# Threshold that selects between the windowed and the full-width build of the relation matrix

A Trainium2 kernel in raw Bass, reviewed for correctness before it was run.

## The reference

~~~python
import numpy as np
import jax
import jax.numpy as jnp
def _softmax(x, axis=-1):
    return jax.nn.softmax(x, axis=axis)
def _gelu(x):
    return jax.nn.gelu(x, approximate=True)
def _silu(x):
    return jax.nn.silu(x)
def _sigmoid(x):
    return jax.nn.sigmoid(x)
def _layernorm(x, axis=-1, eps=1e-05):
    m = jnp.mean(x, axis=axis, keepdims=True)
    v = jnp.var(x, axis=axis, keepdims=True)
    return (x - m) / jnp.sqrt(v + eps)
def _scatter_add(tgt, idx, src, axis=0):
    return tgt.at[idx].add(src)
def _segment_sum(src, seg, n):
    return jax.ops.segment_sum(src, seg, n)
kernel_name = 'mk_gnn_ffn_d2_gnn_r32_11a4a8'
def setup_inputs(seed: int=0):
    np.random.seed(seed)
    _w = jnp.asarray
    def _rec_inputs():
        import jax
        import jax.numpy as jnp
        _gk = jax.random.key(seed)
        x = -0.0002928 + 1 * jax.random.normal(jax.random.fold_in(_gk, 1), (256, 512), jnp.float32)
        _s = jax.random.randint(jax.random.fold_in(_gk, 2), (4096,), 0, 256, jnp.int32)
        _d = jax.random.randint(jax.random.fold_in(_gk, 3), (4096,), 0, 256, jnp.int32)
        _loop = jnp.arange(256, dtype=jnp.int32)
        src = jnp.concatenate([_s, _d, _loop])
        dst = jnp.concatenate([_d, _s, _loop])
        _o = jnp.argsort(dst, stable=True)
        src = src[_o]
        dst = dst[_o]
        edge_type_4 = jax.random.randint(jax.random.fold_in(_gk, 12), (8448,), 0, 4, jnp.int32)
        edge_weight = jax.random.uniform(jax.random.fold_in(_gk, 13), (8448,), jnp.float32, 0.0, 0.999995)
        return (x, src, dst, edge_type_4, edge_weight)
    x, src, dst, edge_type_4, edge_weight = _rec_inputs()
    def _L0_gnn_setup():
        import jax, jax.numpy as jnp
        import numpy as np
        N = 256
        D = 512
        E = 8192
        STEPS = 3
        key = jax.random.key(seed)
        k1, k2, k3 = jax.random.split(key, 3)
        x = jax.random.normal(k1, (N, D), dtype=jnp.float32)
        edge_index = jax.random.randint(k2, (2, E), 0, N, dtype=jnp.int32)
        W = jax.random.normal(k3, (D, D), dtype=jnp.float32) / np.sqrt(D)
        b = jnp.zeros((D,), dtype=jnp.float32)
        diffusion_weights = jnp.ones((STEPS + 1,), dtype=jnp.float32) / (STEPS + 1)
        return {'x': x, 'edge_index': edge_index, 'W': W, 'b': b, 'diffusion_weights': diffusion_weights}
    _L0_gnn_all = _L0_gnn_setup()
    _L0_gnn_in = {k: v for k, v in _L0_gnn_all.items() if k in ('W', 'b', 'diffusion_weights')}
    del _L0_gnn_all
    def _L0_ffn_setup():
        import jax, jax.numpy as jnp
        import numpy as np
        B, S, D, H, E = (4, 64, 512, 8, 8)
        FF = 4 * D
        HD = D // H
        EPS = 1e-05
        def _layernorm(x, g, b):
            mu = jnp.mean(x, axis=-1, keepdims=True)
            var = jnp.mean((x - mu) ** 2, axis=-1, keepdims=True)
            return (x - mu) * jax.lax.rsqrt(var + EPS) * g + b
        key = jax.random.key(seed)
        ks = jax.random.split(key, 16)
        s = 0.02
        return {'x': jax.random.normal(ks[0], (B, S, D), dtype=jnp.float32), 'ln1_g': jnp.ones((D,), jnp.float32), 'ln1_b': jnp.zeros((D,), jnp.float32), 'Wq': jax.random.normal(ks[1], (D, D), jnp.float32) * s, 'bq': jnp.zeros((D,), jnp.float32), 'Wk': jax.random.normal(ks[2], (D, D), jnp.float32) * s, 'bk': jnp.zeros((D,), jnp.float32), 'Wv': jax.random.normal(ks[3], (D, D), jnp.float32) * s, 'bv': jnp.zeros((D,), jnp.float32), 'Wo': jax.random.normal(ks[4], (D, D), jnp.float32) * s, 'bo': jnp.zeros((D,), jnp.float32), 'gate_W': jax.random.normal(ks[5], (D, E), jnp.float32) * s, 'gate_b': jnp.zeros((E,), jnp.float32), 'W1': jax.random.normal(ks[6], (E, D, FF), jnp.float32) * s, 'b1': jnp.zeros((E, FF), jnp.float32), 'W2': jax.random.normal(ks[7], (E, FF, D), jnp.float32) * s, 'b2': jnp.zeros((E, D), jnp.float32)}
    _L0_ffn_all = _L0_ffn_setup()
    _L0_ffn_in = {k: v for k, v in _L0_ffn_all.items() if k in ('ln1_g', 'ln1_b', 'Wq', 'bq', 'Wk', 'bk', 'Wv', 'bv', 'Wo', 'bo', 'gate_W', 'gate_b', 'W1', 'b1', 'W2', 'b2')}
    del _L0_ffn_all
    def _L1_gnn_setup():
        import jax, jax.numpy as jnp
        import numpy as np
        DIM = 512
        NUM_REL = 4
        N_NODES = 50000
        N_EDGES = 5000
        def _layer_norm(x, g, b, eps=1e-05):
            mu = jnp.mean(x, axis=-1, keepdims=True)
            var = jnp.mean((x - mu) ** 2, axis=-1, keepdims=True)
            return (x - mu) * jax.lax.rsqrt(var + eps) * g + b
        key = jax.random.key(seed)
        ks = jax.random.split(key, 16)
        s = 1.0 / np.sqrt(DIM)
        inp = {'x': jax.random.normal(ks[0], (N_NODES, DIM), jnp.float32), 'edge_index': jax.random.randint(ks[1], (2, N_EDGES), 0, N_NODES, jnp.int32), 'edge_type': jax.random.randint(ks[2], (N_EDGES,), 0, NUM_REL, jnp.int32), 'edge_weight': jax.random.uniform(ks[3], (N_EDGES,), jnp.float32), 'W_self': jax.random.uniform(ks[4], (DIM, DIM), jnp.float32, -s, s), 'b_self': jnp.zeros((DIM,), jnp.float32), 'W_rel': jax.random.uniform(ks[5], (NUM_REL, DIM, DIM), jnp.float32, -s, s), 'b_rel': jnp.zeros((NUM_REL, DIM), jnp.float32), 'ln1_g': jnp.ones((DIM,), jnp.float32), 'ln1_b': jnp.zeros((DIM,), jnp.float32), 'ln2_g': jnp.ones((DIM,), jnp.float32), 'ln2_b': jnp.zeros((DIM,), jnp.float32), 'W_ffn1': jax.random.uniform(ks[6], (DIM, 2 * DIM), jnp.float32, -s, s), 'b_ffn1': jnp.zeros((2 * DIM,), jnp.float32), 'W_ffn2': jax.random.uniform(ks[7], (2 * DIM, DIM), jnp.float32, -1.0 / np.sqrt(2 * DIM), 1.0 / np.sqrt(2 * DIM)), 'b_ffn2': jnp.zeros((DIM,), jnp.float32)}
        return inp
    _L1_gnn_all = _L1_gnn_setup()
    _L1_gnn_in = {k: v for k, v in _L1_gnn_all.items() if k in ('W_self', 'b_self', 'W_rel', 'b_rel', 'ln1_g', 'ln1_b', 'ln2_g', 'ln2_b', 'W_ffn1', 'b_ffn1', 'W_ffn2', 'b_ffn2')}
    del _L1_gnn_all
    def _L1_ffn_setup():
        import jax, jax.numpy as jnp
        import numpy as np
        MARK_AX = 0
        OP_MUL = 1
        OPCODE_BASE = 2
        ALU_LO, ALU_HI = (64, 80)
        AX_CARRY_LO, AX_CARRY_HI = (96, 112)
        OUTPUT_LO, OUTPUT_HI = (128, 144)
        NIB_A, NIB_B, RESULT, OP_START = (0, 1, 2, 3)
        GE_DIM = 160
        N_POS = 8
        N_LAYERS = 7
        OPCODE = 27
        def _decode_nibble(x16):
            return jnp.argmax(x16 > 0.5, axis=-1).astype(x16.dtype)
        key = jax.random.key(seed)
        k1, k2, k3 = jax.random.split(key, 3)
        x_bd = jax.random.uniform(k1, (4, 256, 512), dtype=jnp.float32)
        W = jax.random.normal(k2, (N_LAYERS, GE_DIM, GE_DIM), dtype=jnp.float32) * 0.05
        b = jax.random.normal(k3, (N_LAYERS, GE_DIM), dtype=jnp.float32) * 0.01
        return {'x_bd': x_bd, 'W': W, 'b': b}
    _L1_ffn_all = _L1_ffn_setup()
    _L1_ffn_in = {k: v for k, v in _L1_ffn_all.items() if k in ('W', 'b')}
    del _L1_ffn_all
    return {'x': x, 'src': src, 'dst': dst, 'edge_type_4': edge_type_4, 'edge_weight': edge_weight, 'L0_gnn_W': _L0_gnn_in['W'], 'L0_gnn_b': _L0_gnn_in['b'], 'L0_gnn_diffusion_weights': _L0_gnn_in['diffusion_weights'], 'L0_ffn_ln1_g': _L0_ffn_in['ln1_g'], 'L0_ffn_ln1_b': _L0_ffn_in['ln1_b'], 'L0_ffn_Wq': _L0_ffn_in['Wq'], 'L0_ffn_bq': _L0_ffn_in['bq'], 'L0_ffn_Wk': _L0_ffn_in['Wk'], 'L0_ffn_bk': _L0_ffn_in['bk'], 'L0_ffn_Wv': _L0_ffn_in['Wv'], 'L0_ffn_bv': _L0_ffn_in['bv'], 'L0_ffn_Wo': _L0_ffn_in['Wo'], 'L0_ffn_bo': _L0_ffn_in['bo'], 'L0_ffn_gate_W': _L0_ffn_in['gate_W'], 'L0_ffn_gate_b': _L0_ffn_in['gate_b'], 'L0_ffn_W1': _L0_ffn_in['W1'], 'L0_ffn_b1': _L0_ffn_in['b1'], 'L0_ffn_W2': _L0_ffn_in['W2'], 'L0_ffn_b2': _L0_ffn_in['b2'], 'L1_gnn_W_self': _L1_gnn_in['W_self'], 'L1_gnn_b_self': _L1_gnn_in['b_self'], 'L1_gnn_W_rel': _L1_gnn_in['W_rel'], 'L1_gnn_b_rel': _L1_gnn_in['b_rel'], 'L1_gnn_ln1_g': _L1_gnn_in['ln1_g'], 'L1_gnn_ln1_b': _L1_gnn_in['ln1_b'], 'L1_gnn_ln2_g': _L1_gnn_in['ln2_g'], 'L1_gnn_ln2_b': _L1_gnn_in['ln2_b'], 'L1_gnn_W_ffn1': _L1_gnn_in['W_ffn1'], 'L1_gnn_b_ffn1': _L1_gnn_in['b_ffn1'], 'L1_gnn_W_ffn2': _L1_gnn_in['W_ffn2'], 'L1_gnn_b_ffn2': _L1_gnn_in['b_ffn2'], 'L1_ffn_W': _L1_ffn_in['W'], 'L1_ffn_b': _L1_ffn_in['b']}
def reference(x, src, dst, edge_type_4, edge_weight, L0_gnn_W, L0_gnn_b, L0_gnn_diffusion_weights, L0_ffn_ln1_g, L0_ffn_ln1_b, L0_ffn_Wq, L0_ffn_bq, L0_ffn_Wk, L0_ffn_bk, L0_ffn_Wv, L0_ffn_bv, L0_ffn_Wo, L0_ffn_bo, L0_ffn_gate_W, L0_ffn_gate_b, L0_ffn_W1, L0_ffn_b1, L0_ffn_W2, L0_ffn_b2, L1_gnn_W_self, L1_gnn_b_self, L1_gnn_W_rel, L1_gnn_b_rel, L1_gnn_ln1_g, L1_gnn_ln1_b, L1_gnn_ln2_g, L1_gnn_ln2_b, L1_gnn_W_ffn1, L1_gnn_b_ffn1, L1_gnn_W_ffn2, L1_gnn_b_ffn2, L1_ffn_W, L1_ffn_b):
    import jax
    import jax.numpy as jnp
    def _L0_gnn_ref(x, edge_index, W, b, diffusion_weights):
        import jax, jax.numpy as jnp
        import numpy as np
        N = 256
        D = 512
        E = 8192
        STEPS = 3
        h = x @ W + b
        row, col = (edge_index[0], edge_index[1])
        adj = jnp.zeros((N, N), dtype=h.dtype)
        adj = adj.at[row, col].set(1.0)
        adj = adj.at[col, row].set(1.0)
        adj = adj + jnp.eye(N, dtype=h.dtype)
        row_sum = adj.sum(axis=1, keepdims=True)
        adj = adj / jnp.maximum(row_sum, 1.0)
        out = diffusion_weights[0] * h
        cur = h
        for i in range(STEPS):
            cur = adj @ cur
            out = out + diffusion_weights[i + 1] * cur
        return jax.nn.relu(out)
    def _L0_ffn_ref(x, ln1_g, ln1_b, Wq, bq, Wk, bk, Wv, bv, Wo, bo, gate_W, gate_b, W1, b1, W2, b2):
        import jax, jax.numpy as jnp
        import numpy as np
        B, S, D, H, E = (4, 64, 512, 8, 8)
        FF = 4 * D
        HD = D // H
        EPS = 1e-05
        def _layernorm(x, g, b):
            mu = jnp.mean(x, axis=-1, keepdims=True)
            var = jnp.mean((x - mu) ** 2, axis=-1, keepdims=True)
            return (x - mu) * jax.lax.rsqrt(var + EPS) * g + b
        b, s, d = x.shape
        q = (x @ Wq + bq).reshape(b, s, H, HD)
        k = (x @ Wk + bk).reshape(b, s, H, HD)
        v = (x @ Wv + bv).reshape(b, s, H, HD)
        scores = jnp.einsum('bqhd,bkhd->bhqk', q, k) / jnp.sqrt(jnp.float32(HD))
        attn = jax.nn.softmax(scores, axis=-1)
        o = jnp.einsum('bhqk,bkhd->bqhd', attn, v).reshape(b, s, d) @ Wo + bo
        h = _layernorm(x + o, ln1_g, ln1_b)
        t = h.reshape(b * s, d)
        probs = jax.nn.softmax(t @ gate_W + gate_b, axis=-1)
        idx = jnp.argmax(probs, axis=-1)
        gw = jnp.max(probs, axis=-1)
        hid = jax.nn.gelu(jnp.einsum('nd,edf->enf', t, W1) + b1[:, None, :])
        out_all = jnp.einsum('enf,efd->end', hid, W2) + b2[:, None, :]
        onehot = jax.nn.one_hot(idx, E, dtype=t.dtype)
        out = jnp.einsum('ne,end->nd', onehot, out_all)
        out = out * gw[:, None]
        return out.reshape(b, s, d)
    def _L1_gnn_ref(x, edge_index, edge_type, edge_weight, W_self, b_self, W_rel, b_rel, ln1_g, ln1_b, ln2_g, ln2_b, W_ffn1, b_ffn1, W_ffn2, b_ffn2):
        import jax, jax.numpy as jnp
        import numpy as np
        DIM = 512
        NUM_REL = 4
        N_NODES = 50000
        N_EDGES = 5000
        def _layer_norm(x, g, b, eps=1e-05):
            mu = jnp.mean(x, axis=-1, keepdims=True)
            var = jnp.mean((x - mu) ** 2, axis=-1, keepdims=True)
            return (x - mu) * jax.lax.rsqrt(var + eps) * g + b
        n = x.shape[0]
        src, dst = (edge_index[0], edge_index[1])
        xs = x[src]
        total_msg = jnp.zeros_like(xs)
        for r in range(NUM_REL):
            w_r = jnp.where(edge_type == r, edge_weight, 0.0)
            total_msg = total_msg + (xs @ W_rel[r] + b_rel[r]) * w_r[:, None]
        agg = jax.ops.segment_sum(total_msg, dst, num_segments=n)
        deg = jax.ops.segment_sum(edge_weight, dst, num_segments=n)
        agg = agg / jnp.maximum(deg, 1.0)[:, None]
        h = x @ W_self + b_self + agg
        x1 = _layer_norm(x + h, ln1_g, ln1_b)
        ffn = jax.nn.gelu(x1 @ W_ffn1 + b_ffn1, approximate=False) @ W_ffn2 + b_ffn2
        out = _layer_norm(x1 + ffn, ln2_g, ln2_b)
        return out
    def _L1_ffn_ref(x_bd, W, b):
        import jax, jax.numpy as jnp
        import numpy as np
        MARK_AX = 0
        OP_MUL = 1
        OPCODE_BASE = 2
        ALU_LO, ALU_HI = (64, 80)
        AX_CARRY_LO, AX_CARRY_HI = (96, 112)
        OUTPUT_LO, OUTPUT_HI = (128, 144)
        NIB_A, NIB_B, RESULT, OP_START = (0, 1, 2, 3)
        GE_DIM = 160
        N_POS = 8
        N_LAYERS = 7
        OPCODE = 27
        def _decode_nibble(x16):
            return jnp.argmax(x16 > 0.5, axis=-1).astype(x16.dtype)
        B, S, D = x_bd.shape
        mask = (x_bd[..., MARK_AX] >= 0.5) & (x_bd[..., OP_MUL] >= 0.5)
        a_lo = _decode_nibble(x_bd[..., ALU_LO:ALU_LO + 16])
        a_hi = _decode_nibble(x_bd[..., ALU_HI:ALU_HI + 16])
        b_lo = _decode_nibble(x_bd[..., AX_CARRY_LO:AX_CARRY_LO + 16])
        b_hi = _decode_nibble(x_bd[..., AX_CARRY_HI:AX_CARRY_HI + 16])
        op_val = x_bd[..., OPCODE_BASE + OPCODE]
        x_ge = jnp.zeros((B, S, N_POS, GE_DIM), dtype=x_bd.dtype)
        x_ge = x_ge.at[..., 0, NIB_A].set(a_lo)
        x_ge = x_ge.at[..., 1, NIB_A].set(a_hi)
        x_ge = x_ge.at[..., 0, NIB_B].set(b_lo)
        x_ge = x_ge.at[..., 1, NIB_B].set(b_hi)
        x_ge = x_ge.at[..., :, OP_START + OPCODE].set(op_val[..., None])
        h = x_ge
        for i in range(N_LAYERS):
            h = jnp.einsum('bspd,ed->bspe', h, W[i]) + b[i]
            if i < N_LAYERS - 1:
                h = jax.nn.relu(h)
        res_lo = jnp.clip(jnp.round(h[..., 0, RESULT]), 0, 15).astype(jnp.int32)
        res_hi = jnp.clip(jnp.round(h[..., 1, RESULT]), 0, 15).astype(jnp.int32)
        m = mask[..., None].astype(x_bd.dtype)
        add_lo = 2.0 * jax.nn.one_hot(res_lo, 16, dtype=x_bd.dtype) * m
        add_hi = 2.0 * jax.nn.one_hot(res_hi, 16, dtype=x_bd.dtype) * m
        out = x_bd.at[..., OUTPUT_LO:OUTPUT_LO + 16].add(add_lo)
        out = out.at[..., OUTPUT_HI:OUTPUT_HI + 16].add(add_hi)
        return out
    edge_index = jnp.stack([src, dst])
    x = x + _L0_gnn_ref(_layernorm(x, axis=-1), edge_index, L0_gnn_W, L0_gnn_b, L0_gnn_diffusion_weights)
    x = x + _L0_ffn_ref(_layernorm(x, axis=-1)[None], L0_ffn_ln1_g, L0_ffn_ln1_b, L0_ffn_Wq, L0_ffn_bq, L0_ffn_Wk, L0_ffn_bk, L0_ffn_Wv, L0_ffn_bv, L0_ffn_Wo, L0_ffn_bo, L0_ffn_gate_W, L0_ffn_gate_b, L0_ffn_W1, L0_ffn_b1, L0_ffn_W2, L0_ffn_b2)[0]
    x = x + _L1_gnn_ref(_layernorm(x, axis=-1), edge_index, edge_type_4, edge_weight, L1_gnn_W_self, L1_gnn_b_self, L1_gnn_W_rel, L1_gnn_b_rel, L1_gnn_ln1_g, L1_gnn_ln1_b, L1_gnn_ln2_g, L1_gnn_ln2_b, L1_gnn_W_ffn1, L1_gnn_b_ffn1, L1_gnn_W_ffn2, L1_gnn_b_ffn2)
    x = x + _L1_ffn_ref(_layernorm(x, axis=-1)[None], L1_ffn_W, L1_ffn_b)[0]
    return x
_drawn_inputs = setup_inputs
def setup_inputs(seed=0):
    import zlib
    import numpy as np
    out = dict(_drawn_inputs(seed))
    spreads = {'L0_gnn_b': (0.0, 0.1),
     'L0_gnn_diffusion_weights': (0.25, 0.6),
     'L0_ffn_ln1_g': (1.0, 0.2),
     'L0_ffn_ln1_b': (0.0, 0.454),
     'L0_ffn_bq': (0.0, 0.8),
     'L0_ffn_bk': (0.0, 2.0),
     'L0_ffn_bv': (0.0, 0.671),
     'L0_ffn_bo': (0.0, 2.0),
     'L0_ffn_gate_b': (0.0, 0.1),
     'L0_ffn_b1': (0.0, 0.593),
     'L0_ffn_b2': (0.0, 0.326),
     'L1_gnn_b_self': (0.0, 0.1),
     'L1_gnn_b_rel': (0.0, 0.337),
     'L1_gnn_ln1_g': (1.0, 0.2),
     'L1_gnn_ln1_b': (0.0, 0.1),
     'L1_gnn_ln2_g': (1.0, 0.2),
     'L1_gnn_ln2_b': (0.0, 0.1),
     'L1_gnn_b_ffn1': (0.0, 0.444),
     'L1_gnn_b_ffn2': (0.0, 0.1)}
    factors = {'L0_ffn_Wq': 8.0, 'L0_ffn_Wk': 8.0, 'L0_ffn_Wv': 6.588, 'L0_ffn_Wo': 4.341}
    for name, (base, spread) in spreads.items():
        noise = np.random.default_rng([zlib.crc32(name.encode()), seed]).standard_normal(out[name].shape)
        drawn = base * np.exp(spread * noise) if base else spread * noise
        out[name] = jnp.asarray(drawn.astype(out[name].dtype))
    for name, factor in factors.items():
        out[name] = (out[name] * factor).astype(out[name].dtype)
    return out
~~~

## The kernel before

This version passed the check below.

Parts that the change does not touch are left out, as marked.

~~~python
from contextlib import ExitStack
import numpy as np
import concourse.bass as bass
from concourse import mybir
ALU = mybir.AluOpType
ACT = mybir.ActivationFunctionType
F32 = mybir.dt.float32
BF16 = mybir.dt.bfloat16
F16 = mybir.dt.float16
I32 = mybir.dt.int32
AX_X = mybir.AxisListType.X
ds = bass.ds
P = 128
N = 256
D = 512
NT = N // P
KD = D // P
H, HD = 8, 64
NE, FF = 8, 2048
NF = FF // P
R = 4
F2 = 2 * D
NF2 = F2 // P
EDGES = 8448
CH = EDGES // P
GC = 3
GX = NE - 2
CX = CH // GX
GROUPS = [(c, min(GC, CX - c)) for c in range(0, CX, GC)]
GPE = len(GROUPS)
NG = GX * GPE
WD = 32
NW = N // WD
UNROLL = 6
WIDTHS = (128, 256)
GE, GL = 160, 7
GA, GB = P, GE - P
OPCODE = 27
RESULT = 2
EPS = 1e-5
ROUND = 12582912.0
SLOT = 4096
V_BQ, V_BK, V_BF1, V_GA, V_GB = 0, 4, 8, 16, 22
NV = 28
RA_BV, RA_BO, RA_G, RA_B = range(4)
RB_G1, RB_B1, RB_G2, RB_B2, RB_BF2 = range(5)
M_GATE, M_DW, M_B6 = 0, 8, 12
NM = 16
def build(nc, a):
    with ExitStack() as ctx:
        def sb(name, shape, dt=F32):
            return ctx.enter_context(nc.sbuf_tensor(name, shape, dt))
        def sem(name):
            return ctx.enter_context(nc.semaphore(name))
        ps = ctx.enter_context(nc.psum_tensor("ps", [P, 8, 512], F32))
# ... lines 56 to 77 left out
        span = sb("span", [CH, 2])
        winf = sb("winf", [1, 4, NG])
        key = sb("key", [P, CH])
        gatew = sb("gatew", [P, KD, NE])
# ... lines 82 to 90 left out
        cnt = sb("cnt", [1, 2 * NE], I32)
        win = sb("win", [1, NG + 1], I32)
        nib = sb("nib", [P, NT, 4, 16])
        nibm = sb("nibm", [P, NT, 4])
# ... lines 95 to 106 left out
        KW = KD * D
# ... lines 108 to 110 left out
        B = view(s7, 0, (NT, N))
        S = view(s7, 512, (NT, N))
        A = view(s7, 1024, (NT, N))
        AT = view(s7, 1536, (NT, N))
        A2T = view(s7, 2048, (NT, N))
        PT = view(s7, 2560, (NT, N))
# ... lines 117 to 126 left out
        srcoh = [view(rowsAf, b * GC * N, (GC, N)) for b in range(2)]
        relrhs = [view(rowsAf, 2 * GC * N, (GC, WD * R)), view(pre, free + 1024, (GC, WD * R))]
        edge_i = s6[:, 0:3 * CH].bitcast(I32).rearrange("p (a c) -> p a c", a=3)
        degt = xn[:, 0, 0:N]
# ... lines 131 to 138 left out
        GWA = view(ring[:, 5, :], 0, (GL, GE))
        GWB = view(ring[:, 5, :], GL * GE, (GL, GE))
        GW0 = ring[0:3, 5, 2 * GL * GE:2 * GL * GE + GE]
        UT = view(pre, 0, (KD, R, N))
# ... lines 143 to 178 left out
        dstf_ready = sem("dstf_ready")
        dstt_done, span_ready, spant_done, win_ready = map(sem, ("dstt_done", "span_ready", "spant_done", "win_ready"))
        group_built, group_done, group_added = map(sem, ("group_built", "group_done", "group_added"))
        deg_done, rel_ready = sem("deg_done"), sem("rel_ready")
# ... lines 183 to 192 left out
        HB = 2
# ... lines 194 to 282 left out
        CONSTS = 8
# ... lines 284 to 332 left out
        def _(pe):
# ... lines 334 to 477 left out
            pe.wait_ge(permt_ready, 1)
            pe.wait_ge(win_ready, 1)
            pe.wait_ge(cnt_ready, 1)
            pe.wait_ge(zeroed, 1)
            def group(e, m):
# ... lines 483 to 486 left out
                for t in range(NT):
                    for c in range(size):
                        ins = mm(ps[:, HB + b, t * WD * R:(t + 1) * WD * R], srcoh[b][:, c, t * P:(t + 1) * P],
                                 relrhs[b][:, c, :], start=c == 0, stop=c == size - 1)
                ins.then_inc(group_done, 1)
            def hidden(i, s, e, off, w, groups):
                for f in range(NF):
                    half, fi = divmod(f, NF // 2)
                    q = 4 * s + half
                    if fi == 0:
                        pe.wait_ge(slot_in[q], 16 * i + 16)
                    if f >= HB:
                        pe.wait_ge(hid_ready, e * NF + f - HB + 1)
                    w1 = ring[:, q, :].rearrange("p (k n) -> p k n", k=KD)
                    for k in range(KD):
                        ins = mm(ps[:, f % HB, 0:w], w1[:, k, fi * P:(fi + 1) * P], sortT[:, k, ds(off, w)],
                                 start=k == 0, stop=k == KD - 1)
                    ins.then_inc(h_done, 1)
                    if groups and (f + 1) % (NF // GPE) == 0:
                        group(e, f // (NF // GPE))
            def output(i, s, e, w):
                for f in range(NF):
                    half, fi = divmod(f, NF // 2)
                    q = 4 * s + 2 + half
                    if fi == 0:
                        pe.wait_ge(slot_in[q], 16 * i + 16)
                    if f == 0:
                        pe.wait_ge(outs_ready, e + 1)
                    pe.wait_ge(hid_ready, e * NF + f + 1)
                    w2 = ring[:, q, :].rearrange("p (f n) -> p f n", f=NF // 2)
                    for j in range(KD):
                        ins = mm(ps[:, 4 + j, 0:w], w2[:, fi, j * P:(j + 1) * P], hidT[:, f, 0:w],
                                 start=f == 0, stop=f == NF - 1)
                    if f == NF // 2 - 1:
                        ins.then_inc(half_done, 1)
                    if f == NF - 1:
                        ins.then_inc(e2_done, 1)
            def expert(i, s, groups, between=None):
                e = 2 * i + s
                off = pe.value_load(cnt[0:1, ds(e, 1)], min_val=0, max_val=N)
                n = pe.value_load(cnt[0:1, ds(NE + e, 1)], min_val=0, max_val=N)
                by_width(pe, n, lambda w: hidden(i, s, e, off, w, groups))
                if between is not None:
                    between()
                by_width(pe, n, lambda w: output(i, s, e, w))
            def degrees():
                for c in range(2):
                    for t in range(NT):
                        ins = mm(ps[:, HB + c, :], ones[:], rel[:, t, c * 512:(c + 1) * 512], start=t == 0, stop=t == NT - 1)
                ins.then_inc(deg_done, 1)
            with pe.Fori(0, GX // 2) as i:
                for s in range(2):
                    expert(i, s, groups=True)
            wide = pe.value_load(win[0:1, NG:NG + 1], min_val=0, max_val=1)
            with pe.If(wide > 0):
                with pe.Fori(0, CH // GC) as g:
                    with pe.Fori(0, NW) as w:
                        pe.wait_ge(srcoh_built, g + 1)
                        pe.wait_ge(relrhs_built, g * NW + w + 1)
                        for t in range(NT):
                            for c in range(GC):
                                ins = mm(ps[:, HB, t * WD * R:(t + 1) * WD * R], srcoh[0][:, c, t * P:(t + 1) * P],
                                         relrhs[0][:, c, :], start=c == 0, stop=c == GC - 1)
                        ins.then_inc(win_done, 1)
                pe.wait_ge(win_added, CH // GC * NW)
            with pe.Else():
                pe.wait_ge(group_added, NG + NT)
            expert(NE // 2 - 1, 0, groups=False, between=degrees)
            expert(NE // 2 - 1, 1, groups=False)
            pe.wait_ge(outs_ready, NE + 1)
            for u in range(NT):
                for j in range(KD):
                    ins = nc.tensor.transpose(ps[:, u, j * P:(j + 1) * P], outsT[:, j, u * P:(u + 1) * P], ident[:])
            ins.then_inc(outst_done, 1)
            pe.wait_ge(rows_ready, 1)
            for t in range(NT):
                for u in range(NT):
                    ins = mm(ps[:, 2 + t, :], permT[:, u, t * P:(t + 1) * P], sorted_rows[:, u, :], start=u == 0, stop=u == NT - 1)
                ins.then_inc(l0ffn_done, 1)
            pe.wait_ge(xn_ready, 4)
            transposes(0, xn, xt_done)
            pe.wait_ge(rel_ready, 1)
            for n in range(2 * KD):
                f, c = divmod(n, 2)
                if n >= 4:
                    pe.wait_ge(ut_ready, n - 3)
                for u in range(NT):
                    ins = mm(ps[:, 4 + n % 4, :], xn[:, u, f * P:(f + 1) * P], rel[:, u, c * 512:(c + 1) * 512],
                             start=u == 0, stop=u == NT - 1)
                ins.then_inc(u_done, 1)
            pe.wait_ge(xt_ready, 3)
            pe.wait_ge(wself_in, 16)
            for t in range(NT):
                mm(ps[:, 2 + t, :], rsum5[:, t * P:(t + 1) * P], biasR, start=True, stop=False)
                for k in range(KD):
                    mm(ps[:, 2 + t, :], xnT[:, k, t * P:(t + 1) * P], Wself[:, k, :], start=False, stop=False)
            pe.wait_ge(wrel_in, 16)
            pe.wait_ge(ut_ready, 2 * KD)
            for t in range(NT):
                for r in range(R):
                    for k in range(KD):
                        ins = mm(ps[:, 2 + t, :], UT[:, k, r, t * P:(t + 1) * P], Wrel[:, r, k, :],
                                 start=False, stop=r == R - 1 and k == KD - 1)
                ins.then_inc(h1_done, 1)
            pe.wait_ge(xn_ready, 5)
            transposes(0, xn, xt_done)
            pe.wait_ge(xt_ready, 4)
            pe.wait_ge(wf1_in, 16)
            for f in range(NF2):
                if f >= 4:
                    pe.wait_ge(f1_ready, f - 3)
                for k in range(KD):
                    ins = mm(ps[:, 4 + f % 4, 0:N], Wf1[:, k, f * P:(f + 1) * P], xnT[:, k, :], start=k == 0, stop=k == KD - 1)
                ins.then_inc(f1_done, 1)
            pe.wait_ge(wf2_in, 16)
            for f in range(NF2):
                pe.wait_ge(f1_ready, f + 1)
                for t in range(NT):
                    ins = mm(ps[:, 2 + t, :], hT[:, f, t * P:(t + 1) * P], Wf2[:, f, :], start=f == 0, stop=f == NF2 - 1)
            ins.then_inc(f2_done, 1)
            pe.wait_ge(feat_ready, 1)
            for q in range(2):
                for t in range(NT):
                    ins = nc.tensor.transpose(ps[0:3, 4, q * N + t * P:q * N + (t + 1) * P], feat[:, q, t, :], ident[:])
            ins.then_inc(feat_done, 1)
            pe.wait_ge(h0_ready, 1)
            pe.wait_ge(gw_in, 48)
            for q in range(2):
                mm(ps[:, 2 * q, 0:N], GW0[:, 0:GA], h0T[:, q * N:(q + 1) * N], start=True, stop=True)
                mm(ps[0:GB, 2 * q + 1, 0:N], GW0[:, GA:GE], h0T[:, q * N:(q + 1) * N], start=True, stop=True)\
                    .then_inc(ga_done[q], 1)
            for l in range(1, GL - 1):
                for q in range(2):
                    pe.wait_ge(gact_ready[q], l)
                    pe.wait_ge(gdve_ready[q], l)
                    hA, hB = ghA[:, (l - 1) % 2, q, :], ghB[:, (l - 1) % 2, q, :]
                    mm(ps[:, 2 * q, 0:N], GWA[:, l, 0:GA], hA, start=True, stop=False)
                    mm(ps[:, 2 * q, 0:N], GWB[:, l, 0:GA], hB, start=False, stop=True)
                    mm(ps[0:GB, 2 * q + 1, 0:N], GWA[:, l, GA:GE], hA, start=True, stop=False)
                    mm(ps[0:GB, 2 * q + 1, 0:N], GWB[:, l, GA:GE], hB, start=False, stop=True).then_inc(ga_done[q], 1)
            l = GL - 1
            for q in range(2):
                pe.wait_ge(gact_ready[q], l)
                pe.wait_ge(gdve_ready[q], l)
                for t in range(NT):
                    o = ps[:, 5, q * NT + t:q * NT + t + 1]
                    mm(o, ghA[:, (l - 1) % 2, q, t * P:(t + 1) * P], GWA[:, l, RESULT:RESULT + 1], start=True, stop=False)
                    ins = mm(o, ghB[:, (l - 1) % 2, q, t * P:(t + 1) * P], GWB[:, l, RESULT:RESULT + 1], start=False, stop=True)
            ins.then_inc(g_done, 1)
        @block.vector
        def _(dve):
            V = nc.vector
            steps = [0]
            def link(ins):
                steps[0] += 1
                ins.then_inc(dve_step, 1)
                dve.wait_ge(dve_step, steps[0])
            norms = [0]
            def normalise(src, done=None):
                norms[0] += 1
                for t in range(NT):
                    link(V.bn_stats(stats[:, t, :], src[:, t, :]))
                V.bn_aggr(mv[:, 0, :], stats[:, 0, :])
                V.bn_aggr(mv[:, 1, :], stats[:, 1, :]).then_inc(ln_var, 1)
                dve.wait_ge(ln_rstd, norms[0])
                for t in range(NT):
                    ins = V.tensor_scalar(xn[:, t, :], src[:, t, :], mv[:, t, 0:1], rstd[:, t:t + 1], ALU.subtract, ALU.mult)
                    if t == NT - 1 and done is not None:
                        ins.then_inc(done, 1)
                    else:
                        link(ins)
            def affine(gain, shift, done=None):
                link(V.tensor_tensor(xn[:], xn[:], gain.unsqueeze(1).broadcast_to([P, NT, D]), ALU.mult))
                ins = V.tensor_tensor(xn[:], xn[:], shift.unsqueeze(1).broadcast_to([P, NT, D]), ALU.add)
                if done is not None:
                    ins.then_inc(done, 1)
                else:
                    link(ins)
            dve.wait_ge(edge_in, 32)
            link(V.tensor_copy(srcf[:], edge_i[:, 0, :]))
            V.tensor_copy(dstf[:], edge_i[:, 1, :]).then_inc(dstf_ready, 1)
            dve.wait_ge(dstf_ready, 1)
            link(V.tensor_copy(key[:], edge_i[:, 2, :]))
            link(V.scalar_tensor_tensor(key[:], dstf[:], float(R), key[:], ALU.mult, ALU.add))
            dve.wait_ge(consts, CONSTS)
            dve.wait_ge(x_in, 16)
            dve.wait_ge(dstt_done, 1)
            V.tensor_reduce(span[:, 0:1], ps[0:CH, 6, 0:P], AX_X, ALU.min)
            V.tensor_reduce(span[:, 1:2], ps[0:CH, 6, 0:P], AX_X, ALU.max).then_inc(span_ready, 1)
            dve.wait_ge(spant_done, 1)
            for m, op in enumerate((ALU.min, ALU.max)):
                ext = ps[0:1, 7, m * CH:(m + 1) * CH].rearrange("p (e c) -> p e c", c=CX)
                by_expert = winf[:, m, :].rearrange("p (e m) -> p e m", m=GPE)
                for g, (first, size) in enumerate(GROUPS):
                    ins = V.tensor_reduce(by_expert[:, :, g], ext[:, :, first:first + size], AX_X, op)
                link(ins)
            link(V.tensor_scalar(winf[:, 0, :], winf[:, 0, :], float(N - WD), None, ALU.min))
            link(V.tensor_tensor(winf[:, 2, :], winf[:, 1, :], winf[:, 0, :], ALU.subtract))
            link(V.tensor_reduce(winf[:, 3, 0:1], winf[:, 2, :], AX_X, ALU.max))
            V.tensor_scalar(win[:, 0:NG], winf[:, 0, :], float(R), None, ALU.mult)
            V.tensor_scalar(win[:, NG:], winf[:, 3, 0:1], float(WD), None, ALU.is_ge).then_inc(win_ready, 1)
            dve.wait_ge(win_ready, 1)
            def adj_chunk(c, s):
                V.tensor_scalar(onehot[:, s, 0, :], iota[:, 0:N], srcf[:, ds(c, 1)], None, ALU.is_equal)
                V.tensor_scalar(onehot[:, s, 1, :], iota[:, 0:N], dstf[:, ds(c, 1)], None, ALU.is_equal).then_inc(adj_built, 1)
            for s in range(UNROLL):
                adj_chunk(s, s)
            with dve.Fori(1, CH // UNROLL) as i:
                for s in range(UNROLL):
                    dve.wait_ge(adj_used, (i - 1) * UNROLL + s + 1)
                    adj_chunk(i * UNROLL + s, s)
            normalise(x, xn_ready)
            dve.wait_ge(adj_used, CH)
            V.tensor_scalar(B, ps[:, 0:2, 0:N], 1.0, None, ALU.min).then_inc(b_ready, 1)
            dve.wait_ge(b_ready, 1)
            dve.wait_ge(bt_done, 1)
            link(V.tensor_tensor(S, B, ps[:, 2, :].rearrange("p (t n) -> p t n", t=NT), ALU.add))
            link(V.tensor_scalar(S, S, 1.0, None, ALU.min))
            for t in range(NT):
                diag = S[:, t, t * P:(t + 1) * P]
                link(V.tensor_tensor(diag, diag, ident[:], ALU.add))
            link(V.tensor_reduce(sm[:, 8, :], S, AX_X, ALU.add))
            link(V.tensor_scalar(sm[:, 8, :], sm[:, 8, :], 1.0, None, ALU.max))
            link(V.reciprocal(sm[:, 9, :], sm[:, 8, :]))
            for t in range(NT):
                ins = V.tensor_scalar(A[:, t, :], S[:, t, :], sm[:, 9, t:t + 1], None, ALU.mult)
            ins.then_inc(a_ready, 1)
            dve.wait_ge(at_done, 1)
            V.tensor_copy(AT, ps[:, 3, :].rearrange("p (t n) -> p t n", t=NT)).then_inc(at_ready, 1)
            dve.wait_ge(rows_in, 32)
            dve.wait_ge(at_ready, 1)
            link(V.tensor_scalar(PT, AT, misc[:, M_DW + 1:M_DW + 2], None, ALU.mult))
            for t in range(NT):
                diag = PT[:, t, t * P:(t + 1) * P]
                link(V.scalar_tensor_tensor(diag, ident[:], misc[:, M_DW:M_DW + 1], diag, ALU.mult, ALU.add))
            dve.wait_ge(a2_done, 1)
            V.tensor_copy(A2T, ps[:, 4, :].rearrange("p (t n) -> p t n", t=NT)).then_inc(a2_ready, 1)
            dve.wait_ge(a2_ready, 1)
            link(V.scalar_tensor_tensor(PT, A2T, misc[:, M_DW + 2:M_DW + 3], PT, ALU.mult, ALU.add))
            dve.wait_ge(a3_done, 1)
            V.scalar_tensor_tensor(PT, ps[:, 5, :].rearrange("p (t n) -> p t n", t=NT), misc[:, M_DW + 3:M_DW + 4], PT,
                                   ALU.mult, ALU.add).then_inc(pt_ready, 1)
            dve.wait_ge(gt_done, 1)
            V.tensor_copy(rrow, ps[0:1, 2, 0:N])
            V.tensor_copy(xnT[:], ps[:, 6:8, :].rearrange("p b (k n) -> p (b k) n", k=2)).then_inc(gt_ready, 1)
            for t in range(NT):
                dve.wait_ge(l0_done, t + 1)
                link(V.scalar_tensor_tensor(x[:, t, :], ps[:, 4 + t, :], 0.0, x[:, t, :], ALU.max, ALU.add))
            normalise(x, xn_ready)
            dve.wait_ge(xt_done, 1)
            V.tensor_copy(xnT[:], ps[:, 0:2, :].rearrange("p b (k n) -> p (b k) n", k=2)).then_inc(xt_ready, 1)
            dve.wait_ge(xn_ready, 2)
            dve.wait_ge(small_in, 48)
            dve.wait_ge(q_done, 1)
            for j in range(KD):
                ins = V.tensor_scalar(qT[:, j, :], ps[:, 2 + j // 2, (j % 2) * N:(j % 2 + 1) * N],
                                      vec[:, V_BQ + j:V_BQ + j + 1], HD ** -0.5, ALU.add, ALU.mult)
            ins.then_inc(q_ready, 1)
            dve.wait_ge(v_done, 1)
            V.tensor_tensor(vR, ps[:, 6:8, :], rowsA[:, RA_BV, :].unsqueeze(1).broadcast_to([P, NT, D]), ALU.add).then_inc(v_ready, 1)
            link(V.tensor_tensor(xn[:], xn[:], rowsA[:, RA_BO, :].unsqueeze(1).broadcast_to([P, NT, D]), ALU.add))
            def row_max(h):
                dve.wait_ge(score_done, h + 1)
                link(V.tensor_reduce(sm[:, 4, :], ps[:, h % 2, :].rearrange("p (t n) -> p t n", t=NT), AX_X, ALU.max))
                V.tensor_scalar(sm[:, 2 * (h % 2), :], sm[:, 4, :], -1.0, None, ALU.mult).then_inc(neg_max, 1)
                dve.wait_ge(neg_max, h + 1)
            row_max(0)
            for h in range(H):
                dve.wait_ge(exp_done, h + 1)
                link(V.reciprocal(sm[:, 10, :], sm[:, 2 * (h % 2) + 1, :]))
                for t in range(NT):
                    ins = V.tensor_scalar(prob[:, h % 2, t, :], prob[:, h % 2, t, :], sm[:, 10, t:t + 1], None, ALU.mult)
                ins.then_inc(prob_ready, 1)
                dve.wait_ge(prob_ready, h + 1)
                if h + 1 < H:
                    row_max(h + 1)
                dve.wait_ge(probt_done, h + 1)
                if h >= 2:
                    dve.wait_ge(av_done, h - 1)
                V.tensor_copy(probT[:, h % 2], ps[:, 2 + h % 2, :].rearrange("p (u n) -> p u n", u=NT)).then_inc(probt_ready, 1)
                dve.wait_ge(av_done, h + 1)
                p0 = HD * (h % 2)
                V.tensor_copy(oT[p0:p0 + HD, h // 2, :], ps[p0:p0 + HD, 4 + h % 4, 0:N]).then_inc(ot_ready, 1)
            for t in range(NT):
                dve.wait_ge(o_done, t + 1)
                link(V.tensor_tensor(xn[:, t, :], ps[:, t, :], xn[:, t, :], ALU.add))
            normalise(xn)
            affine(rowsA[:, RA_G, :], rowsA[:, RA_B, :], xn_ready)
            dve.wait_ge(xt_done, 2)
            V.tensor_copy(xnT[:], ps[:, 2:4, :].rearrange("p b (k n) -> p (b k) n", k=2)).then_inc(xt_ready, 1)
            dve.wait_ge(gate_done, 1)
            link(V.tensor_tensor(g8[:, 0], ps[:, 4, 0:NT * NE].rearrange("p (t e) -> p t e", t=NT),
                                 misc[:, M_GATE:M_GATE + NE].unsqueeze(1).broadcast_to([P, NT, NE]), ALU.add))
            link(V.tensor_reduce(sm[:, 4, :], g8[:, 0], AX_X, ALU.max))
            V.tensor_scalar(sm[:, 5, :], sm[:, 4, :], -1.0, None, ALU.mult).then_inc(gate_max, 1)
            dve.wait_ge(gate_exp, 1)
            link(V.reciprocal(sm[:, 10, :], sm[:, 6, :]))
            for t in range(NT):
                link(V.tensor_scalar(g8[:, 1, t, :], g8[:, 1, t, :], sm[:, 10, t:t + 1], None, ALU.mult))
            link(V.tensor_reduce(sm[:, 7, :], g8[:, 1], AX_X, ALU.max))
            for t in range(NT):
                link(V.scalar_tensor_tensor(g8[:, 2, t, :], g8[:, 1, t, :], sm[:, 7, t:t + 1], desc8[:], ALU.is_ge, ALU.mult))
            link(V.tensor_reduce(sm[:, 11, :], g8[:, 2], AX_X, ALU.max))
            for t in range(NT):
                V.tensor_scalar(g8[:, 3, t, :], desc8[:], sm[:, 11, t:t + 1], None, ALU.is_equal)
                ins = V.tensor_scalar(g8[:, 4, t, :], desc8[:], sm[:, 11, t:t + 1], None, ALU.is_lt)
            ins.then_inc(route_ready, 1)
            dve.wait_ge(route_ready, 1)
            dve.wait_ge(cum_done, 1)
            V.tensor_copy(cnt[:], ps[0:1, 5, NT * NE:(NT + 2) * NE]).then_inc(cnt_ready, 1)
            link(V.tensor_tensor(g8[:, 5], g8[:, 3], ps[:, 5, 0:NT * NE].rearrange("p (t e) -> p t e", t=NT), ALU.mult))
            link(V.tensor_reduce(sm[:, 9, :], g8[:, 5], AX_X, ALU.add))
            for t in range(NT):
                ins = V.tensor_scalar(perm[:, t, :], iota[:, 0:N], sm[:, 9, t:t + 1], None, ALU.is_equal)
            ins.then_inc(perm_ready, 1)
            dve.wait_ge(sort_done, 1)
            V.tensor_copy(sortT[:, :, 0:N], ps[:, 2:4, :].rearrange("p b (k n) -> p (b k) n", k=2)).then_inc(sort_ready, 1)
            dve.wait_ge(permt_done, 1)
            V.tensor_copy(permT, ps[:, 6, :].rearrange("p (u n) -> p u n", u=NT)).then_inc(permt_ready, 1)
            def sources(b, first, size):
                for c in range(size):
                    ins = V.tensor_scalar(srcoh[b][:, c, :], iota[:, 0:N], srcf[:, ds(first + c, 1)], None, ALU.is_equal)
                return ins
            def weights(b, first, size, col):
                for c in range(size):
                    ins = V.tensor_scalar(relrhs[b][:, c, :], iota[:, ds(col, WD * R)], key[:, ds(first + c, 1)],
                                          edge_w[:, ds(first + c, 1)], ALU.is_equal, ALU.mult)
                return ins
            def add_window(bank, col):
                part = rel[:, :, ds(col, WD * R)]
                return V.tensor_tensor(part, ps[:, bank, 0:NT * WD * R].rearrange("p (t n) -> p t n", t=NT), part, ALU.add)
            def window(n):
                return dve.value_load(win[0:1, ds(n, 1)], min_val=0, max_val=(N - WD) * R)
            def expert(i, s, groups, between=None):
                e = 2 * i + s
                def build(m):
                    n, (first, size) = e * GPE + m, GROUPS[m]
                    sources(m % 2, e * CX + first, size)
                    weights(m % 2, e * CX + first, size, window(n)).then_inc(group_built, 1)
                def add(m):
                    n = e * GPE + m
                    col = window(n)
                    dve.wait_ge(group_done, n + 1)
                    dve.wait_ge(group_added, n + NT)
                    add_window(HB + m % 2, col).then_inc(group_added, 1)
                if groups:
                    build(0)
                    for m in range(1, GPE):
                        build(m)
                        add(m - 1)
                    add(GPE - 1)
                if between is not None:
                    between()
                off = dve.value_load(cnt[0:1, ds(e, 1)], min_val=0, max_val=N)
                n = dve.value_load(cnt[0:1, ds(NE + e, 1)], min_val=0, max_val=N)
                def place(w):
                    dve.wait_ge(ebias_in[s], 16 * i + 16)
                    dve.wait_ge(e2_done, e + 2)
                    dve.wait_ge(outs_ready, e + 1)
                    for j in range(KD):
                        ins = V.tensor_scalar(outsT[:, j, ds(off, w)], ps[:, 4 + j, 0:w],
                                              ebias[:, s, NF + j:NF + j + 1], None, ALU.add)
                    ins.then_inc(outs_ready, 1)
                by_width(dve, n, place)
            def by_degree():
                dve.wait_ge(deg_done, 1)
                sums = ps[:, HB:HB + 2, :].rearrange("p c (d r) -> p (c d) r", r=R)
                link(V.tensor_reduce(degt, sums, AX_X, ALU.add))
                link(V.tensor_tensor(mask5, ps[Q0:Q0 + R, HB:HB + 2, :].rearrange("p c (d r) -> p (c d) r", r=R),
                                     ident[Q0:Q0 + R, Q0:Q0 + R].unsqueeze(1).broadcast_to([R, N, R]), ALU.mult))
                link(V.tensor_scalar(degt, degt, 1.0, None, ALU.max))
                link(V.reciprocal(degt, degt))
                link(V.tensor_reduce(rsum5[0:R, :], mask5, AX_X, ALU.add))
                link(V.tensor_tensor(rsum5[0:R, :], rsum5[0:R, :], degt[Q0:Q0 + R, :], ALU.mult))
                for t in range(NT):
                    v = rel[:, t, :].rearrange("p (d r) -> p d r", r=R)
                    ins = V.tensor_tensor(v, v, degt.unsqueeze(2).broadcast_to([P, N, R]), ALU.mult)
                ins.then_inc(rel_ready, 1)
            dve.wait_ge(cnt_ready, 1)
            dve.wait_ge(group_added, NT)
            with dve.Fori(0, GX // 2) as i:
                for s in range(2):
                    expert(i, s, groups=True)
            wide = dve.value_load(win[0:1, NG:NG + 1], min_val=0, max_val=1)
            with dve.If(wide > 0):
                V.memset(rel[:], 0.0).then_inc(rel_cleared, 1)
                dve.wait_ge(rel_cleared, 1)
                with dve.Fori(0, CH // GC) as g:
                    sources(0, g * GC, GC).then_inc(srcoh_built, 1)
                    with dve.Fori(0, NW) as w:
                        weights(0, g * GC, GC, w * (WD * R)).then_inc(relrhs_built, 1)
                        dve.wait_ge(win_done, g * NW + w + 1)
                        add_window(HB, w * (WD * R)).then_inc(win_added, 1)
                        dve.wait_ge(win_added, g * NW + w + 1)
            with dve.Else():
                dve.wait_ge(group_added, NG + NT)
            expert(NE // 2 - 1, 0, groups=False, between=by_degree)
            expert(NE // 2 - 1, 1, groups=False)
            dve.wait_ge(outst_done, 1)
            V.tensor_copy(sorted_rows, ps[:, 0:2, :]).then_inc(rows_ready, 1)
            for t in range(NT):
# ... lines 888 to 925 left out
            ins.then_inc(feat_ready, 1)
            link(V.tensor_scalar(m2[:], xn[:, :, 0], 0.5, None, ALU.is_ge))
            link(V.tensor_scalar(sm[:, 0, :], xn[:, :, 1], 0.5, 2.0, ALU.is_ge, ALU.mult))
            link(V.tensor_tensor(m2[:], m2[:], sm[:, 0, :], ALU.mult))
            dve.wait_ge(feat_done, 1)
# ... lines 931 to 951 left out
def kernel(**inputs):
# ... lines 953 to 961 left out
    GW = g["L1_ffn_W"].transpose(0, 2, 1)
# ... lines 963 to 992 left out
    for name, v in arrays.items():
        v = c(v)
        sent[f"in_{name}"] = v
        aps[name] = nc.dram_tensor(f"in_{name}", v.shape, mybir.dt.from_np(v.dtype), kind="ExternalInput").ap()
    aps["out"] = nc.dram_tensor("out_0", (N, D), F32, kind="ExternalOutput").ap()
# ... lines 998 to 1001 left out
~~~

## The change

The relation matrix `rel` is normally built from sorted edge groups. Each group touches one window of `WD` destinations, and its matmuls run between the expert matmuls. A flag in `win[:, NG:]` selects a second path for graphs whose groups span more than one window: it clears `rel` and rebuilds it from every edge group against every window. The change lowers the threshold of that flag to zero, so the full-width path runs on the check's own inputs and must give the same `rel`.

~~~diff
--- before.py
+++ after.py
@@ -683,9 +683,9 @@
             link(V.tensor_scalar(winf[:, 0, :], winf[:, 0, :], float(N - WD), None, ALU.min))
             link(V.tensor_tensor(winf[:, 2, :], winf[:, 1, :], winf[:, 0, :], ALU.subtract))
             link(V.tensor_reduce(winf[:, 3, 0:1], winf[:, 2, :], AX_X, ALU.max))
             V.tensor_scalar(win[:, 0:NG], winf[:, 0, :], float(R), None, ALU.mult)
-            V.tensor_scalar(win[:, NG:], winf[:, 3, 0:1], float(WD), None, ALU.is_ge).then_inc(win_ready, 1)
+            V.tensor_scalar(win[:, NG:], winf[:, 3, 0:1], 0.0, None, ALU.is_ge).then_inc(win_ready, 1)
             dve.wait_ge(win_ready, 1)
             def adj_chunk(c, s):
                 V.tensor_scalar(onehot[:, s, 0, :], iota[:, 0:N], srcf[:, ds(c, 1)], None, ALU.is_equal)
                 V.tensor_scalar(onehot[:, s, 1, :], iota[:, 0:N], dstf[:, ds(c, 1)], None, ALU.is_equal).then_inc(adj_built, 1)
~~~

## The check

The check is the build for the chip, then a run in the instruction-level simulator with its race detector on. The run must end, and the outputs must be finite and agree with the reference within bounds. The ways it can end:

A. it passes
B. a data race: two accesses to the same memory (SBUF, PSUM or DRAM) that nothing orders, a PSUM bank conflict among them
C. a semaphore race: a wait that different increments can meet, or an increment or clear that is not ordered with a wait and can change what the wait sees
D. deadlock or hang: instructions wait on each other for ever, whether the build finds the cycle, the simulator stops, or the run times out
E. NaN or inf turns up in an output or on the way
F. wrong values: finite, but they differ from the reference by more than the check allows
G. a read of memory that was never written or still holds another tile's data, or an access out of bounds
H. the build refuses the kernel: no space, an operand or instruction that the hardware rules do not allow, or a check of the builder such as low-precision accumulation
I. the chip stops the program with an error

## The review, before the run

**What the flag becomes.** `winf[:, 2, :]` is the group maximum minus `min(group minimum, N - WD)`. It is never negative, so `is_ge 0.0` always gives 1. PE and DVE load the same word after `win_ready`, so both take the `If` body. That body was built before but, on a graph of narrow groups, never executed.

**Constants.** CH=66, GX=6, CX=11, groups of 3,3,3,2, GPE=4, NG=24, NT=2, NW=8. The wide loop makes 22·8 = 176 trips.

**Loop handshake, safe.** Per trip, DVE increments `relrhs_built` once, and PE waits for `g * NW + w + 1`. PE increments `win_done` once, and DVE waits for the same number. `win_added` ends at 176, which is PE's `CH // GC * NW`. `srcoh_built` reaches g+1 before the eight trips of g. Each semaphore has one incrementing engine, and no cycle appears.

**Buffer reuse in the loop, safe.** `relrhs[0]` and `srcoh[0]` are rewritten only after `win_done`. PE rewrites bank `HB` only after the next `relrhs_built`, which DVE issues after waiting on `win_added`.

**Entry to the loop on PE, safe.** Bank 2 was last read by add n=22. Add n=23 waits `group_added >= 25`, which covers it. `srcoh[0]` and `relrhs[0]` were last read by group 22, and `group_done` was waited for.

**Degrees, safe.** `degrees` writes banks 2 and 3 after `win_added >= 176`. Add n=23, the last reader of bank 3, is earlier in the same DVE stream than those increments.

**PSUM accumulation, safe.** The two t halves use columns 0–127 and 128–255 of one bank. The second `start` comes after the first half has finished, and every column read has been written.

**Indices and values, safe.** Columns end at 7·128+128 = 1024, and chunks end at 65. All 66 chunks are added once after the clear, so the partial sums already in `rel` are not counted twice. Only fp32 grouping differs.

**Entry to the loop on DVE, doubtful.** The wide body opens with `V.memset(rel[:], 0.0).then_inc(rel_cleared, 1)`. The previous DVE access to `rel` is the last `add_window(HB + m % 2, col).then_inc(group_added, 1)`, n=23, which reads and writes a window of `rel` and takes `group_added` to 26.

Only the `Else` arms contain `wait_ge(group_added, NG + NT)`. The strongest `group_added` wait visible on DVE before the memset is add 23's own, for 25.

The waits in `place` for e=5 are `ebias_in`, `e2_done >= 7` and `outs_ready >= 6`. PE's part of these follows group 23, which precedes add 23. None is visibly raised by anything that waited for add 23. The `outs_ready` increment of `place(5)` comes later in the DVE stream, but DVE does not wait for it before the memset. The wait on `rel_cleared` comes after the memset, too late for this pair.

The two writes are therefore ordered only by DVE program order. The Trainium skill, in "VectorE: DVE Perf Modes", says that back-to-back DVE instructions are not a data-visibility fence, citing read-after-write cases. The kernel follows that caution with `link` and self-waits such as `outs_ready` in `place`. This pair is write-after-write plus write-after-read. In-order hardware would probably give the right bytes, but a happens-before detector that grants no order without a semaphore reports it. If the detector exempts such pairs on one engine, the kernel passes.

**Not visible.** The DMA, scalar and GpSimd blocks are left out. A reload of the `rowsA` area keyed on the end of the normal groups would also collide with the longer use of `srcoh[0]`.

Least trust: the memset of `rel` directly after the last, unwaited window add.

A 0.38, B 0.52, C 0.02, D 0.02, E 0.01, F 0.03, G 0.01, H 0.005, I 0.005

Forecast: B.

## The result

The version failed with a data race.

~~~text
RaceCondition: Single-core race (core 0)
WRITE(rel) without proper synchronization with prior op WRITE(rel) which is DVE instruction #455, but this WRITE is only synchronized with DVE instructions through #454.
Prior Instruction I-4441 : DVE TensorTensor out=[dt.float32@rel_set:R[DVE_tmp_4444][[2048, 128], [1024, 2], [1, 128]]] in=[dt.float32@ps_set+1536:[[4096, 128], [1, 256]], dt.float32@rel_set:R[DVE_tmp_4444][[2048, 128], [1024, 2], [1, 128]]] op=AluOpType.add  update:S[group_added]++1
Current Instruction I-4567 : DVE Memset out=[dt.float32@rel_set:[[2048, 128], [1, 2048]]] mode=Const constant=0  update:S[rel_cleared]++1
~~~

## The repair

A later version passed the same check. Against the failing version:

~~~diff
--- before.py
+++ after.py
@@ -863,18 +863,19 @@
                     ins = V.tensor_tensor(v, v, degt.unsqueeze(2).broadcast_to([P, N, R]), ALU.mult)
                 ins.then_inc(rel_ready, 1)
             dve.wait_ge(cnt_ready, 1)
             dve.wait_ge(group_added, NT)
             with dve.Fori(0, GX // 2) as i:
                 for s in range(2):
                     expert(i, s, groups=True)
             wide = dve.value_load(win[0:1, NG:NG + 1], min_val=0, max_val=1)
             with dve.If(wide > 0):
+                dve.wait_ge(group_added, NG + NT)
                 V.memset(rel[:], 0.0).then_inc(rel_cleared, 1)
                 dve.wait_ge(rel_cleared, 1)
                 with dve.Fori(0, CH // GC) as g:
                     sources(0, g * GC, GC).then_inc(srcoh_built, 1)
                     with dve.Fori(0, NW) as w:
                         weights(0, g * GC, GC, w * (WD * R)).then_inc(relrhs_built, 1)
                         dve.wait_ge(win_done, g * NW + w + 1)
                         add_window(HB, w * (WD * R)).then_inc(win_added, 1)
                         dve.wait_ge(win_added, g * NW + w + 1)
~~~

## Why

The new threshold makes `V.tensor_scalar(win[:, NG:], winf[:, 3, 0:1], 0.0, None, ALU.is_ge)` always give 1, because the group maximum minus its clipped minimum is never negative. PE and DVE therefore take `If(wide > 0)`. The threshold is not itself the unordered access. It sends the run into a body whose first statement lacks a wait.

The first message operand can be placed by counting. The TensorTensor reads `ps_set+1536`. With 512 fp32 words per bank, that is bank 3, or `HB + 1`, so m is 1 or 3. Every add except the last of all is covered by the next add's `dve.wait_ge(group_added, n + NT)`. What remains is e = 5, m = 3, n = 5·4 + 3 = 23, the last window add before the flag is loaded.

`group_added` stands at NT = 2 before the groups start, and each of the 24 adds raises it by one. Add 23 itself waits for 23 + 2 = 25, the value that add 22 produces, and then raises the count to 26. In DVE order `build(3)` comes before `add(2)`, so adds 22 and 23 are neighbours apart from the register load of `window(n)` and add 23's two waits. This fits "only synchronized with DVE instructions through #454" for prior "DVE instruction #455", although the tool's numbering rule is not shown.

After add 23, DVE runs `place` for e = 5. Its visible waits are `ebias_in`, `e2_done` for 7 and `outs_ready` for 6. None of them is shown to be raised by anything that waited for add 23. Then `V.memset(rel[:], 0.0)` writes all of `rel`, including the window that add 23 wrote. Only DVE program order separates the two, and the detector does not accept that as an order. `dve.wait_ge(rel_cleared, 1)` orders what follows the memset, not what precedes it. The `Else` arm has `dve.wait_ge(group_added, NG + NT)`; the `If` arm had no equivalent.

The earlier version held the same unguarded body and passed. The likely reading is that its flag was 0 on these inputs, so only the `Else` arm ran. No run prints the flag.

The repair adds one line, `dve.wait_ge(group_added, NG + NT)`, before the memset. NG + NT is 26, reached only when add 23 has completed, so the write has a completed predecessor. This is a real ordering, not a silenced check. It cannot block, since all 24 adds precede it in the same DVE stream and their waits do not depend on the wide body.

The diff against the failing version has no other line. The threshold stays at 0.0, so the repaired version also takes the wide path. Its pass therefore covers the 176 window trips, the clear and the resulting values. It also shows that the PE arm needs no `group_added` wait of its own: its first matmul waits for `srcoh_built` and `relrhs_built`, which DVE now raises after the new wait.

Not settled: whether the failing version's numbers would have been wrong, since the tool stopped at the race. The bodies left out, `by_width` among them, are also unseen.

## On a chip

Harm on a chip is unlikely but not excluded: as `place` is written, KD = 4 `V.tensor_scalar` instructions and a wait for expert 5's output matmuls stand between the last add and the memset. The Trainium skill, in "VectorE: DVE Perf Modes", measures stale data for consecutive Vector instructions without a semaphore and says that one intervening Vector op removed it, but those are read-after-write cases, and no write-after-write is measured there. This rests on that page and the code; nothing was run on a chip.

## The review in hindsight

The review named the pair that the tool reported and chose the right letter. The deciding step was to ask which wait on DVE covers add 23: "The strongest `group_added` wait visible on DVE before the memset is add 23's own, for 25." It set that against the 26 which only the `Else` arm waits for, then went through the waits of `place(5)` and found none that helped.

One real flaw is that it called the memset "directly after the last, unwaited window add" and argued from "back-to-back DVE instructions". The four `tensor_scalar` instructions of `place` for e = 5 lie between the two. This does not change the detector's view, because they bring no wait on add 23, but it weakens the hardware argument.

Its statement that the body was, "on a graph of narrow groups, never executed" before holds by the code for such a graph; that the check's graph is one is only made likely by the earlier pass.

## What to carry to other kernels

When a change makes a formerly idle branch run, check the first access of that branch to each shared buffer against the last access before the branch, including accesses by the same engine. Compare the waits of the two arms: one that only the `Else` arm holds is a good place to look. In a chain where step n waits for the count left by step n-1, no step of the chain has waited for the last one, so check that the next access to the same data waits for the full total or is ordered after the last step in another way.
